# A change to a kernel

A Trainium2 kernel in raw Bass. Each change is traced through the code before it is run; then its result is given, and at the end why.

## The inputs

From the reference program:

~~~python
kernel_name = 'mk_cond_resid_d2_seqx_r4_6b2098'
_drawn_inputs = setup_inputs
def setup_inputs(seed: int=0):
    np.random.seed(seed)
    _w = jnp.asarray
    def _rec_inputs():
        import jax
        import jax.numpy as jnp
        _rk = jax.random.key(seed)
        x = -0.0003929 + 0.9999 * jax.random.normal(jax.random.fold_in(_rk, 1), (128, 64, 256), jnp.float32)
        _lenS = 64 - jax.random.randint(jax.random.fold_in(_rk, 7), (128,), 0, max(1, 64 // 4) + 1, jnp.int32)
        _lenS2 = 64 - jax.random.randint(jax.random.fold_in(_rk, 8), (128,), 0, max(1, 64 // 4) + 1, jnp.int32)
        itok_B_0_2 = jax.random.randint(jax.random.fold_in(_rk, 11), (128,), 0, 3, jnp.int32)
        condB_zX = jax.random.uniform(jax.random.fold_in(_rk, 12), (128,), jnp.float32, 0.0, 0.983423)
        condB_zY = jax.random.uniform(jax.random.fold_in(_rk, 13), (128,), jnp.float32, 0.0, 0.979075)
        condB_zR = jax.random.uniform(jax.random.fold_in(_rk, 14), (128,), jnp.float32, 0.0, 0.9968)
        return (x, itok_B_0_2, condB_zX, condB_zY, condB_zR)
    x, itok_B_0_2, condB_zX, condB_zY, condB_zR = _rec_inputs()
    def _L0_cond_setup():
        import jax, jax.numpy as jnp
        import numpy as np
        B, S, D, F, E = (8, 512, 256, 1024, 5)
        def _dense(x, wi_, wo_):
            return jax.nn.relu(x @ wi_) @ wo_
        key = jax.random.key(seed)
        ks = jax.random.split(key, 9)
        sc = 0.02
        return {'hidden_states': jax.random.normal(ks[0], (B, S, D), jnp.float32), 'type_label': jax.random.randint(ks[1], (B,), 0, E, jnp.int32), 'wi': jax.random.normal(ks[2], (E, D, F), jnp.float32) * sc, 'wo': jax.random.normal(ks[3], (E, F, D), jnp.float32) * sc, 'swi': jax.random.normal(ks[4], (2, D, F), jnp.float32) * sc, 'swo': jax.random.normal(ks[5], (2, F, D), jnp.float32) * sc, 'g1': jax.random.normal(ks[6], (3 * D, D), jnp.float32) * sc, 'g2': jax.random.normal(ks[7], (D, 3), jnp.float32) * sc}
    _L0_cond_all = _L0_cond_setup()
    _L0_cond_in = {k: v for k, v in _L0_cond_all.items() if k in ('wi', 'wo', 'swi', 'swo', 'g1', 'g2')}
    del _L0_cond_all
    def _L1_cond_setup():
        import jax, jax.numpy as jnp
        import numpy as np
        key = jax.random.key(seed)
        k1, k2, k3, k4 = jax.random.split(key, 4)
        B, H, W = (64, 256, 256)
        return {'y': jax.random.uniform(k1, (B, H, W), dtype=jnp.float32), 'zX': jax.random.uniform(k2, (B, 1), dtype=jnp.float32), 'zY': jax.random.uniform(k3, (B, 1), dtype=jnp.float32), 'zR': jax.random.uniform(k4, (B, 1), dtype=jnp.float32), 'dx': 1, 'dy': 1}
    _L1_cond_all = _L1_cond_setup()
    _L1_cond_in = {k: v for k, v in _L1_cond_all.items() if k in ()}
    del _L1_cond_all
    return {'x': x, 'itok_B_0_2': itok_B_0_2, 'condB_zX': condB_zX, 'condB_zY': condB_zY, 'condB_zR': condB_zR, 'L0_cond_wi': _L0_cond_in['wi'], 'L0_cond_wo': _L0_cond_in['wo'], 'L0_cond_swi': _L0_cond_in['swi'], 'L0_cond_swo': _L0_cond_in['swo'], 'L0_cond_g1': _L0_cond_in['g1'], 'L0_cond_g2': _L0_cond_in['g2']}
def setup_inputs(seed=0):
    import zlib
    import numpy as np
    out = dict(_drawn_inputs(seed))
    spreads = {}
    factors = {'L0_cond_g1': 8.0, 'L0_cond_g2': 8.0}
    for name, (base, spread) in spreads.items():
        noise = np.random.default_rng([zlib.crc32(name.encode()), seed]).standard_normal(out[name].shape)
        drawn = base * np.exp(spread * noise) if base else spread * noise
        out[name] = jnp.asarray(drawn.astype(out[name].dtype))
    for name, factor in factors.items():
        out[name] = (out[name] * factor).astype(out[name].dtype)
    return out
~~~

## The kernel

This version passes the check below. Parts that the changes do not touch are left out, as marked.

~~~python
from contextlib import ExitStack
import concourse.bass as bass
from concourse import mybir
F32 = mybir.dt.float32
F32R = mybir.dt.float32r
I32 = mybir.dt.int32
ALU = mybir.AluOpType
ACT = mybir.ActivationFunctionType
AX_X = mybir.AxisListType.X
NS, S, D, F, E = 128, 64, 256, 1024, 5
NC = F // 128
NBIG, NSMALL = 14, 7
NU = NBIG + NSMALL
NSLOT = 8 * NBIG + 4 * NSMALL
NT = NS // 8
RING = 4
NH = 4
LAG = 2
POOL_CUTS = {(0, 2), (0, 3), (1, 0), (1, 1), (1, 2), (1, 3)}
ROWS_AT = 3
class Count:
    def __init__(self, sem):
        self.sem = sem
        self.n = 0
    def up(self, k=1):
        self.n += k
        return self.n
def cond_resid_program(nc, x, itok, zx, zy, zr, wi, wo, swi, swo, g1, g2, out):
    eo_d = nc.dram_tensor("eo_scratch", (NS + NSLOT, S, D), F32, kind="Internal").ap()
    ctx = ExitStack()
    with ctx:
        def sb(name, shape, dt=F32, c=ctx):
            return c.enter_context(nc.sbuf_tensor(name, shape, dt))
        def sem(name):
            return Count(ctx.enter_context(nc.semaphore(name)))
        SWH = [sb(f"swh{i}", [128, 2, F], F32R) for i in range(2)]
        SWL = [sb(f"swl{i}", [128, 2, F], F32R) for i in range(2)]
        SWO = [sb(f"swo{i}", [128, NC, 2 * D], F32R) for i in range(2)]
        HH = sb("hh", [128, NH, 512], F32R)
        HL = sb("hl", [128, NH, 512], F32R)
        XH = [sb(f"xh{i}", [128, 2, 512], F32R) for i in range(2)]
        XL = [sb(f"xl{i}", [128, 2, 512], F32R) for i in range(2)]
        XS = [sb(f"xs{i}", [128, 4, D]) for i in range(2)]
        EO = [sb(f"eo{i}", [128, 4, D]) for i in range(2)]
        ident = sb("ident", [128, 128])
        ltri = sb("ltri", [128, 128])
        ones = sb("ones", [128, 128])
        rowi = sb("rowi", [128, NSLOT])
        b8 = sb("b8", [128, 128])
        outdef = sb("outdef", [1, NSLOT])
        pid = sb("pid", [128, 3], I32)
        pidf = sb("pidf", [128, 3])
        mask16 = sb("mask16", [128, NT])
        itk = sb("itk", [128, 1], I32)
        cols = sb("cols", [128, 3])
        tmp = sb("tmp", [128, 24])
        oneh = sb("oneh", [128, E])
        ci = sb("ci", [128, 3, E], I32)
        rows6 = sb("rows6", [128, 6, E])
# ... lines 60 to 64 left out
        tab = sb("tab", [1, 3, NSLOT], I32)
        S01 = sb("s01", [128, 2, D])
        gT = sb("gT", [128, 6, 128])
        g2s = sb("g2s", [128, 2, 3])
        sm = sb("sm", [128, 12])
        vals = sb("vals", [128, 6])
        wx = sb("wx", [128, 6, NT])
        WB = sb("wb", [128, 6, NT])
        NZ = sb("nz", [128, NT])
        C2 = sb("c2", [128, NT])
        with ExitStack() as early:
            EWH = [sb(f"ewh{i}", [128, 2, F], F32R, early) for i in range(2)]
            EWL = [sb(f"ewl{i}", [128, 2, F], F32R, early) for i in range(2)]
            EWO = [sb(f"ewo{i}", [128, NC, 2 * D], F32R, early) for i in range(2)]
            RW = [sb(f"rw{i}", [128, 1024], F32, early) for i in range(4)]
        EI = [sb(f"ei{i}", [128, 4, D]) for i in range(2)]
        Y = [sb(f"y{i}", [128, 6, D]) for i in range(2)]
        SS = sb("ss", [128, 4, D])
        QQ = sb("qq", [128, 4, D])
        OT = [sb(f"ot{i}", [128, 4, D]) for i in range(2)]
        g1s = sb("g1s", [128, 6, D])
        E0 = sb("e0", [128, D])
        z1 = sb("z1", [128, 2, 128])
        selb = sb("selb", [128, 128])
        ring = [ctx.enter_context(nc.psum_tensor(f"ring{i}", [128, 512], F32)) for i in range(RING)]
        acc = [ctx.enter_context(nc.psum_tensor(f"acc{i}", [128, 512], F32)) for i in range(4)]
        s_rp = sem("s_rp")
        s_ra = sem("s_ra")
        s_rf = sem("s_rf")
        s_h = sem("s_h")
        s_ap = sem("s_ap")
        s_aa = sem("s_aa")
        s_af = sem("s_af")
        s_ws = [sem(f"s_ws{i}") for i in range(4)]
        s_wx = [sem(f"s_wx{i}") for i in range(4)]
        s_wa = sem("s_wa")
        s_wd = sem("s_wd")
        s_wp = sem("s_wp")
        s_x = [sem(f"s_x{i}") for i in range(2)]
        s_st = [sem(f"s_st{i}") for i in range(2)]
# ... lines 105 to 114 left out
        pe, act, dve, sp, pool = [], [], [], [], []
        def wait(q, s, n):
            if n > 0:
                q.append(lambda e: e.wait_ge(s.sem, n))
        def vstep(fn, *waits):
            for s, n in waits:
                wait(dve, s, n)
            wait(dve, s_v, s_v.n)
            dve.append(lambda e: fn(e).then_inc(s_v.sem, 1))
            return s_v.up()
        def item_pe(fn, *waits):
            r = s_rp.n
            bank = ring[r % RING]
            wait(pe, s_rf, r - RING + 1)
            for s, n in waits:
                wait(pe, s, n)
            pe.append(lambda e: fn(e, bank).then_inc(s_rp.sem, 1))
            s_rp.up()
            return r
        def pool_step(fn):
            pool.append(lambda e: fn(e).then_inc(s_p.sem, 1))
            return s_p.up()
# ... lines 137 to 149 left out
        v_const = pool_step(lambda e: e.iota(outdef[:], [[1, NSLOT]], base=NS, channel_multiplier=0,
                                             allow_small_or_imprecise_dtypes=True))
        def dma(q, s, to, of, *waits):
            for w, n in waits:
                wait(q, w, n)
            q.append(lambda e: e.dma_start(to, of).then_inc(s.sem, 16))
            return s.up(16)
# ... lines 157 to 160 left out
        def perm_part1():
            T = lambda i: tmp[:, i:i + 1]
            vstep(lambda e: e.memset(cols[:, 1:2], 1.0))
            vstep(lambda e: e.memset(rows6[:, 3:5, 0:1], 0.0))
            vstep(lambda e: e.tensor_scalar(pid[:, 1:2], pid[:, 0:1], 7, None, ALU.bitwise_and), (s_p, v_pid))
            vstep(lambda e: e.tensor_scalar(pid[:, 2:3], pid[:, 0:1], 3, None, ALU.logical_shift_right))
            vstep(lambda e: e.tensor_copy(pidf[:], pid[:]))
            vstep(lambda e: e.tensor_copy(cols[:, 0:1], pidf[:, 0:1]))
            vstep(lambda e: e.tensor_copy(T(0), itk[:]), (s_it, 16))
            vstep(lambda e: e.tensor_scalar(T(1), T(0), 0.0, float(E), ALU.is_lt, ALU.mult))
            vstep(lambda e: e.tensor_tensor(T(2), T(0), T(1), ALU.add))
            vstep(lambda e: e.tensor_scalar(cols[:, 2:3], T(2), 0.0, float(E - 1), ALU.max, ALU.min))
            return vstep(lambda e: e.tensor_scalar(oneh[:], rowi[:, 0:E], cols[:, 2:3], None, ALU.is_equal),
                         (s_p, v_row))
        def perm_part2(r):
            bank = ring[r % RING]
            T = lambda i: tmp[:, i:i + 1]
            wait(dve, s_rp, r + 1)
            vstep(lambda e: e.tensor_copy(rows6[:, 5, :], bank[:, 0:E]))
            wait(dve, s_v, s_v.n)
            dve.append(lambda e: e.tensor_scalar(ci[:, 0, :], bank[:, E:2 * E], 3.0, None, ALU.add)
                       .then_inc(s_rf.sem, 1))
            s_rf.up()
            steps = []
            def later(fn, *waits):
                steps.append(lambda: vstep(fn, *waits))
            later(lambda e: e.tensor_scalar(ci[:, 1, :], ci[:, 0, :], 2, None, ALU.logical_shift_right),
                  (s_rf, s_rf.n))
# ... lines 189 to 212 left out
            return steps
        def piece_src(a, b, p):
            if p < 2:
                return a[:, :, p * 512:(p + 1) * 512]
            return b[:, (p - 2) * 4:(p - 1) * 4, :]
        def wi_view(a):
            return a.rearrange("(k p) f -> p k f", p=128)
        def wo_view(b):
            return b.rearrange("(c p) d -> p c d", p=128)
        def raw(p):
            return RW[p][:].rearrange("q (k f) -> q k f", k=2) if p < 2 else \
                RW[p][:].rearrange("q (c d) -> q c d", c=4)
        def load_piece(ws, p, src):
            return dma(sp, s_ws[p], raw(p), src, *([cut[ws - 1, p]] if ws else []))
        cut = {}
        def cut_piece(ws, p, wt, free):
            wh, wl, woc = wt
            if p < 2:
                hi, lo = wh[:, :, p * 512:(p + 1) * 512], wl[:, :, p * 512:(p + 1) * 512]
            else:
                hi, lo = woc[:, (p - 2) * 4:(p - 1) * 4, 0:D], woc[:, (p - 2) * 4:(p - 1) * 4, D:2 * D]
            wait(act, *((s_ws[p], 16 * (ws + 1)) if ws < 2 else (s_wx[p], 16 * (ws - 1))))
            wait(act, s_ap, free)
            act.append(lambda e: e.activation(hi, raw(p), ACT.Copy).then_inc(s_wa.sem, 1))
            q, s = (pool, s_wp) if (ws, p) in POOL_CUTS else (dve, s_wd)
            wait(q, s_wa, s_wa.up())
            q.append(lambda e: e.tensor_tensor(lo, raw(p), hi.bitcast(F32), ALU.subtract).then_inc(s.sem, 1))
            cut[ws, p] = (s, s.up())
        xt_item = {}
        xt_free = {}
        def transpose_items(tile, kind):
            slot = tile % 2
            src = XS[slot]
            hi, lo = XH[slot], XL[slot]
            def item(blocks):
                def go(e, bank):
                    for k, j, c in blocks:
                        m = e.transpose(bank[:, c:c + 128], src[:, j, k * 128:(k + 1) * 128], ident[:])
                    return m
                def run():
                    r = item_pe(go, (s_x[slot], tile_x[tile]), (s_p, v_ident))
                    bank = ring[r % RING]
                    if kind == "big":
                        k = blocks[0][0]
                        h_, l_, ps = hi[:, k, :], lo[:, k, :], bank[:]
                    elif kind == "small":
                        h_, l_ = hi[:, :, 0:256], lo[:, :, 0:256]
                        ps = bank[:].rearrange("p (k n) -> p k n", k=2)
                    else:
                        h_, l_ = hi[:, :, 0:256], lo[:, :, 0:256]
                        ps = bank[:].rearrange("p (k n) -> p k n", k=2)
                    wait(act, s_rp, max(r + 1, xt_free.get(tile - 2, 0)))
                    act.append(lambda e: e.activation(h_, ps, ACT.Copy).then_inc(s_ra.sem, 1))
                    wait(dve, s_ra, s_ra.up())
                    dve.append(lambda e: e.tensor_tensor(l_, ps, h_.bitcast(F32), ALU.subtract)
                               .then_inc(s_rf.sem, 1))
                    s_rf.up()
                    assert s_rf.n == r + 1
                    xt_item[tile] = r
                return run
            if kind == "big":
                return [item([(k, j, j * 128) for j in range(4)]) for k in range(2)]
            if kind == "small":
                return [item([(k, j, k * 256 + j * 128) for k in range(2) for j in range(2)])]
            return [item([(k, 0, k * 256 + j * 128) for k in range(2) for j in range(2)])]
        passes = []
        passes.append(dict(kind="pre", tile=0, nb=1, n=256, w=(SWH[0], SWL[0], SWO[0]), ws=0, i=0))
        passes.append(dict(kind="pre", tile=0, nb=1, n=256, w=(SWH[1], SWL[1], SWO[1]), ws=1, i=1))
        for u in range(NU):
            big = u < NBIG
            passes.append(dict(kind="exp", tile=1 + u, nb=4 if big else 2, n=512 if big else 256,
                               w=(EWH[u % 2], EWL[u % 2], EWO[u % 2]), ws=2 + u, i=u))
        for t in range(NT):
            for b in range(2):
                passes.append(dict(kind="sh", tile=1 + NU + t, nb=4, n=512,
                                   w=(SWH[b], SWL[b], SWO[b]), ws=b, i=t, b=b))
        kind_of = {0: "pre"}
        for q in passes[2:]:
            kind_of[q["tile"]] = "small" if q["n"] == 256 else "big"
        chunks = [(n, c) for n in range(len(passes)) for c in range(NC)]
        item_of = {}
        bank_free = [0] * 4
        acc_up = {}
        h_free = {}
        st_val = {}
        y_free = {}
        def first_product(g):
            n, c = chunks[g]
            q = passes[n]
            wh, wl, _ = q["w"]
            xh, xl = XH[q["tile"] % 2], XL[q["tile"] % 2]
            w = q["n"]
            def go(e, bank):
                cs = slice(c * 128, (c + 1) * 128)
                for k in range(2):
                    e.matmul(bank[:, 0:w], wh[:, k, cs], xh[:, k, 0:w], start=(k == 0), stop=False)
                    e.matmul(bank[:, 0:w], wh[:, k, cs], xl[:, k, 0:w], start=False, stop=False)
                    m = e.matmul(bank[:, 0:w], wl[:, k, cs], xh[:, k, 0:w], start=False, stop=(k == 1))
                return m
            r = item_pe(go, cut[q["ws"], c // 4], (s_rf, xt_item[q["tile"]] + 1))
            item_of[g] = r
            if c == NC - 1:
                xt_free[q["tile"]] = r + 1
        def take_h(g):
            n, c = chunks[g]
            q = passes[n]
            w = 128 if q["kind"] == "pre" else q["n"]
            r = item_of[g]
            bank = ring[r % RING]
            hh, hl = HH[:, g % NH, 0:w], HL[:, g % NH, 0:w]
            wait(act, s_rp, r + 1)
            wait(act, *h_free.get(g - NH, (s_h, 0)))
            act.append(lambda e: e.activation(hh, bank[:, 0:w], ACT.Relu).then_inc(s_ra.sem, 1))
            wait(dve, s_ra, s_ra.up())
            dve.append(lambda e: e.scalar_tensor_tensor(hl, bank[:, 0:w], 0.0, hh.bitcast(F32), ALU.max,
                                                        ALU.subtract).then_inc(s_rf.sem, 1))
            s_rf.up()
            assert s_rf.n == r + 1
        def second_product(g):
            n, c = chunks[g]
            q = passes[n]
            woc = q["w"][2]
            wait(pe, s_rf, item_of[g] + 1)
            wait(pe, *cut[q["ws"], 2 + c // 4])
            for j in range(q["nb"]):
                js = slice(j * 128, (j + 1) * 128)
                if c == 0:
                    wait(pe, s_af, bank_free[j])
                last = (c == NC - 1)
                def go(e, j=j, js=js, last=last):
                    e.matmul(acc[j][:, 0:2 * D], HH[:, g % NH, js], woc[:, c, :], start=(c == 0), stop=False)
                    m = e.matmul(acc[j][:, D:2 * D], HL[:, g % NH, js], woc[:, c, 0:D], start=False, stop=last)
                    if last:
                        m.then_inc(s_ap.sem, 1)
                    elif j == q["nb"] - 1:
                        m.then_inc(s_h.sem, 1)
                pe.append(go)
                if last:
                    acc_up[n, j] = s_ap.up()
            h_free[g] = (s_ap, s_ap.n) if last else (s_h, s_h.up())
        def evacuate(n):
            q = passes[n]
            for j in range(q["nb"]):
                if q["kind"] == "pre":
                    dst, scale = S01[:, q["i"], :], None
                elif q["kind"] == "exp":
                    dst, scale = EO[q["i"] % 2][:, j, :], None
                    if j == 0 and q["i"] >= 2:
                        wait(act, s_st[q["i"] % 2], st_val[q["i"] - 2])
                else:
                    dst, scale = EO[q["b"]][:, j, :], WB[:, 1 + q["b"], q["i"]:q["i"] + 1]
                    if j == 0:
                        if q["i"] == 0:
                            wait(act, s_st[q["b"]], s_st[q["b"]].n)
                            wait(act, s_rf, wb_item + 1)
                        else:
                            wait(act, s_v, u_free[q["i"] - 1, q["b"]])
                wait(act, s_ap, acc_up[n, j])
                if scale is None:
                    act.append(lambda e, j=j, dst=dst: e.activation(dst, acc[j][:, 0:D], ACT.Copy)
                               .then_inc(s_aa.sem, 1))
                else:
                    act.append(lambda e, j=j, dst=dst, scale=scale: e.activation(
                        dst, acc[j][:, 0:D], ACT.Copy, scale=scale).then_inc(s_aa.sem, 1))
                wait(dve, s_aa, s_aa.up())
                if scale is None:
                    dve.append(lambda e, j=j, dst=dst: e.tensor_tensor(dst, acc[j][:, D:2 * D], dst, ALU.add)
                               .then_inc(s_af.sem, 1))
                else:
                    dve.append(lambda e, j=j, dst=dst, scale=scale: e.scalar_tensor_tensor(
                        dst, acc[j][:, D:2 * D], scale, dst, ALU.mult, ALU.add).then_inc(s_af.sem, 1))
                bank_free[j] = s_af.up()
            q["done"] = s_af.n
        u_free = {}
        wb_item = None
        y_done = {}
        regs = {}
        def table_value(e, q, k, row, slot, hi):
            e.reg_load(regs[q][k], tab[0:1, row, slot:slot + 1])
            return e.snap(regs[q][k], min_val=0, max_val=hi)
        def slots_of(u):
            return (8 * u, 8) if u < NBIG else (8 * NBIG + 4 * (u - NBIG), 4)
        def load_unit_weights(u):
            s0, _ = slots_of(u)
            def go(e):
                v = table_value(e, "pool", 0, 2, s0, E - 1)
                a = wi[bass.ds(v, 1), :, :].rearrange("a (k p) f -> p (a k) f", p=128)
                b = wo[bass.ds(v, 1), :, :].rearrange("a (c p) d -> p (a c) d", p=128)
                for p in (0, 2, 1, 3):
                    e.wait_ge(need[p][0].sem, need[p][1])
                    e.dma_start(raw(p), piece_src(a, b, p)).then_inc(s_wx[p].sem, 16)
            need = [cut[1 + u, p] for p in range(4)]
            for p in range(4):
                s_wx[p].up(16)
            pool.append(go)
        def load_unit_x(u):
            tile = 1 + u
            s0, k = slots_of(u)
            slot = tile % 2
            if tile >= 2:
                wait(sp, s_rp, xt_item[tile - 2] + 1)
            def go(e):
                for b in range(k):
                    v = table_value(e, "sp", b % 4, 0, s0 + b, NS - 1)
                    e.dma_start(XS[slot][b:128:k, 0:k // 2, :],
                                x[bass.ds(v, 1), :, :].rearrange("a (p j) d -> (a p) j d", p=128 // k)) \
                        .then_inc(s_x[slot].sem, 16)
            sp.append(go)
            tile_x[tile] = s_x[slot].up(16 * k)
        def store_unit(u):
            s0, k = slots_of(u)
            wait(sp, s_af, passes[2 + u]["done"])
            def go(e):
                for b in range(k):
                    v = table_value(e, "sp", b % 4, 1, s0 + b, NS + NSLOT - 1)
                    e.dma_start(eo_d[bass.ds(v, 1), :, :].rearrange("a (p j) d -> (a p) j d", p=128 // k),
                                EO[u % 2][b:128:k, 0:k // 2, :]).then_inc(s_st[u % 2].sem, 16)
            sp.append(go)
            st_val[u] = s_st[u % 2].up(16 * k)
        def load_tile_x(t):
            tile = 1 + NU + t
            waits = [(s_rp, xt_item[tile - 2] + 1)]
            if t >= 2:
                waits.append((s_v, y_free[t - 2]))
            tile_x[tile] = dma(sp, s_x[tile % 2], XS[tile % 2][:].rearrange("p j d -> p (j d)"),
                               x[8 * t:8 * t + 8, :, :].rearrange("b (p j) d -> p b (j d)", j=4), *waits)
        ei_val = {}
        def load_tile_eo(t):
            waits = [(s_v, y_free[t - 2])] if t >= 2 else []
            ei_val[t] = dma(sp, s_ei[t % 2], EI[t % 2][:].rearrange("p j d -> p (j d)"),
                            eo_d[8 * t:8 * t + 8, :, :].rearrange("b (p j) d -> p b (j d)", j=4), *waits)
        def gate_transposes(dst0, srcs, *waits):
            def go(e, bank):
                for a, src in enumerate(srcs):
                    m = e.transpose(bank[:, a * 128:(a + 1) * 128], src, ident[:])
                return m
            r = item_pe(go, *waits)
            bank = ring[r % RING]
            n = len(srcs)
            wait(dve, s_rp, r + 1)
            dve.append(lambda e: e.tensor_copy(gT[:, dst0:dst0 + n, :].rearrange("p a n -> p (a n)"),
                                               bank[:, 0:n * 128]).then_inc(s_rf.sem, 1))
            s_rf.up()
        def gate_hidden():
            def go(e, bank):
                for m in range(2):
                    for k in range(6):
                        i = e.matmul(bank[:, m * 128:(m + 1) * 128], g1s[:, k, m * 128:(m + 1) * 128],
                                     gT[:, k, :], start=(k == 0), stop=(k == 5))
                return i
            r = item_pe(go, (s_rf, s_rf.n), (s_g, 32))
            bank = ring[r % RING]
            wait(dve, s_rp, r + 1)
            dve.append(lambda e: e.tensor_scalar(z1[:].rearrange("p a n -> p (a n)"), bank[:, 0:256], 0.0,
                                                 None, ALU.max).then_inc(s_rf.sem, 1))
            s_rf.up()
        def gate_softmax():
            def go(e, bank):
                for m in range(2):
                    i = e.matmul(bank[:, 0:3], z1[:, m, :], g2s[:, m, :], start=(m == 0), stop=(m == 1))
                return i
            r = item_pe(go, (s_rf, s_rf.n))
            bank = ring[r % RING]
            wait(dve, s_rp, r + 1)
            wait(dve, s_v, s_v.n)
            dve.append(lambda e: e.tensor_copy(sm[:, 0:3], bank[:, 0:3]).then_inc(s_rf.sem, 1))
            s_rf.up()
            vstep(lambda e: e.tensor_reduce(sm[:, 3:4], sm[:, 0:3], AX_X, ALU.max), (s_rf, s_rf.n))
            v = vstep(lambda e: e.tensor_scalar(sm[:, 4:5], sm[:, 3:4], -1.0, None, ALU.mult))
            wait(act, s_v, v)
            act.append(lambda e: e.activation(sm[:, 5:8], sm[:, 0:3], ACT.Exp, bias=sm[:, 4:5])
                       .then_inc(s_q.sem, 1))
# ... lines 485 to 490 left out
        def gate_masks():
            vstep(lambda e: e.tensor_scalar(mask16[:], rowi[:, 0:NT], pidf[:, 2:3], None, ALU.is_equal))
            vstep(lambda e: e.tensor_scalar(selb[:], b8[:], pidf[:, 1:2], None, ALU.is_equal))
            for a in range(3, 6):
                vstep(lambda e, a=a: e.tensor_scalar(wx[:, a, :], mask16[:], vals[:, a:a + 1], None, ALU.mult),
                      (s_z, 48))
        def gate_spread(v):
# ... lines 498 to 500 left out
            bank = ring[r % RING]
            wait(dve, s_rp, r + 1)
            dve.append(lambda e: e.tensor_copy(WB[:].rearrange("p a t -> p (a t)"), bank[:, 0:6 * NT])
                       .then_inc(s_rf.sem, 1))
            s_rf.up()
            vstep(lambda e: e.tensor_scalar(NZ[:], WB[:, 5, :], -1.0, None, ALU.mult), (s_rf, s_rf.n))
# ... lines 507 to 510 left out
        def inner(t):
            return Y[t % 2][:, 1:5, :]
        def residual(t):
            tile = 1 + NU + t
            sc = WB[:, 0, t:t + 1]
            y_free[t] = vstep(lambda e: e.scalar_tensor_tensor(
                inner(t), EI[t % 2][:], sc, XS[tile % 2][:], ALU.mult, ALU.add),
                (s_ei[t % 2], ei_val[t]), (s_x[tile % 2], tile_x[tile]))
        def add_u(t, b):
            v = vstep(lambda e: e.tensor_tensor(inner(t), inner(t), EO[b][:], ALU.add), (s_af, s_af.n))
            u_free[t, b] = v
            y_done[t] = v
        hal = {}
        def halos(t):
            y = Y[t % 2]
            dma(sp, s_hal[t % 2], y[8:128, 0, :], y[0:120, 4, :], (s_v, y_done[t]))
            dma(sp, s_hal[t % 2], y[0:120, 5, :], y[8:128, 1, :])
            dma(sp, s_hal[t % 2], y[0:8, 0, :], y[0:8, 2, :])
            hal[t] = dma(sp, s_hal[t % 2], y[120:128, 5, :], y[120:128, 3, :])
        def lap_x(t):
            y = inner(t)
            vstep(lambda e: e.tensor_tensor(SS[:, :, 1:D - 1], y[:, :, 0:D - 2], y[:, :, 2:D], ALU.add))
            vstep(lambda e: e.tensor_scalar(SS[:, :, 0:D:D - 1], y[:, :, 1:D:D - 3], 2.0, None, ALU.mult))
            wait(act, s_v, y_done[t])
            if t >= 1:
                wait(act, s_v, q_free[t - 1])
            act.append(lambda e: e.activation(QQ[:], y, ACT.Identity, scale=NZ[:, t:t + 1],
                                              bias=C2[:, t:t + 1]).then_inc(s_q.sem, 1))
            q_val[t] = s_q.up()
        q_val, q_free, out_val, o_done = {}, {}, {}, {}
        def react(t):
            vstep(lambda e: e.tensor_tensor(QQ[:], QQ[:], inner(t), ALU.mult), (s_q, q_val[t]))
        def add_x(t):
            vstep(lambda e: e.scalar_tensor_tensor(QQ[:], SS[:], WB[:, 3, t:t + 1], QQ[:], ALU.mult, ALU.add))
        def lap_y(t):
            y = Y[t % 2]
            vstep(lambda e: e.tensor_tensor(SS[:], y[:, 0:4, :], y[:, 2:6, :], ALU.add),
                  (s_hal[t % 2], hal[t]))
        def finish(t):
            ot = OT[t % 2]
            waits = [(s_out[t % 2], out_val[t - 2])] if t >= 2 else []
            v = vstep(lambda e: e.scalar_tensor_tensor(ot[:], SS[:], WB[:, 4, t:t + 1], QQ[:], ALU.mult, ALU.add),
                      *waits)
            q_free[t] = v
            o_done[t] = v
        def store_tile(t):
            out_val[t] = dma(sp, s_out[t % 2], out[8 * t:8 * t + 8, :, :].rearrange("b (p j) d -> p b (j d)", j=4),
                             OT[t % 2][:].rearrange("p j d -> p (j d)"), (s_v, o_done[t]))
        first = len(passes) - 2 * NT
        for p in (0, 2, 1, 3):
            load_piece(0, p, piece_src(wi_view(swi[0]), wo_view(swo[0]), p))
        v_oneh = perm_part1()
        def counts(e, bank):
            e.matmul(bank[:, 0:E], ltri[:], oneh[:], start=True, stop=True)
            return e.matmul(bank[:, E:2 * E], ones[:], oneh[:], start=True, stop=True)
        def rows(e, bank):
            e.matmul(bank[0:1, 0:NSLOT], cols[:, 0:1], msel[:], start=True, stop=True)
            e.matmul(bank[0:1, NSLOT:2 * NSLOT], cols[:, 1:2], msel[:], start=True, stop=True)
            return e.matmul(bank[0:1, 2 * NSLOT:3 * NSLOT], cols[:, 2:3], msel[:], start=True, stop=True)
        r = item_pe(counts, (s_v, v_oneh), (s_p, v_ltri))
        steps = perm_part2(r)
        def some(k):
            for _ in range(min(k, len(steps))):
                steps.pop(0)()
        for run in transpose_items(0, "pre"):
            run()
        some(3)
        cut_piece(0, 0, passes[0]["w"], 0)
        some(4)
        cut_piece(0, 2, passes[0]["w"], 0)
        some(3)
        gate_v = None
        G = len(chunks)
        for g in range(G + LAG):
            n, c = chunks[g] if g < G else (len(passes), g - G)
            q = passes[n] if n < len(passes) else dict(kind="end", i=NT)
            if n == 0 and c == ROWS_AT:
                assert not steps
                r = item_pe(rows, (s_v, s_v.n))
                bank = ring[r % RING]
                vstep(lambda e, bank=bank: e.tensor_copy(rowf[:].rearrange("p a n -> p (a n)"),
                                                         bank[0:1, 0:2 * NSLOT]), (s_rp, r + 1))
                dve.append(lambda e, bank=bank: e.tensor_copy(tab[:, 2, :], bank[0:1, 2 * NSLOT:3 * NSLOT])
                           .then_inc(s_rf.sem, 1))
                s_rf.up()
                vstep(lambda e: e.tensor_copy(tab[:, 0, :], rowf[:, 0, :]))
                for eng in (sp, pool):
                    wait(eng, s_rf, s_rf.n)
                    wait(eng, s_v, s_v.n)
                vstep(lambda e: e.scalar_tensor_tensor(rowf[:, 1, :], rowf[:, 1, :], 0.5, outdef[:],
# ... lines 601 to 606 left out
                dma(sp, s_g, g2s[:], g2.rearrange("(k p) d -> p k d", p=128))
                wait(sp, s_v, tab_v)
            last_tile = 1 + NU + NT - 1
            if q["kind"] != "end" and not (q["kind"] == "pre" and q["i"] == 0) and \
                    not (q["kind"] == "sh" and q["b"] == 0) and q["tile"] < last_tile:
# ... lines 612 to 619 left out
            if n == first:
# ... lines 621 to 624 left out
                if c == 7:
                    gate_hidden()
            if n == first + 1 and c == 0:
                gate_v = gate_softmax()
            if n == first + 1 and c == 1:
                wb_item = gate_spread(gate_v)
            if g < G:
                first_product(g)
                take_h(g)
                if n == 0:
                    some(5)
            if g >= LAG:
                second_product(g - LAG)
                if chunks[g - LAG][1] == NC - 1:
                    evacuate(chunks[g - LAG][0])
            if n == 0 and c == 0:
                cut_piece(0, 1, passes[0]["w"], 0)
            if n == 0 and c == 1:
                cut_piece(0, 3, passes[0]["w"], 0)
                for p in (0, 2, 1, 3):
                    load_piece(1, p, piece_src(wi_view(swi[1]), wo_view(swo[1]), p))
            if n == 0 and c in (2, 3, 4, 5):
                cut_piece(1, (0, 2, 1, 3)[c - 2], passes[1]["w"], 0)
            if n == 0 and c == 6:
                load_unit_weights(0)
            if 1 <= n < 1 + NU:
                u = n - 1
                when = {2: 0, 3: 2, 5: 1, 6: 3} if u else {5: 0, 7: 2}
                if c in when:
                    free = acc_up[u, passes[u]["nb"] - 1] if u >= 2 else 0
                    cut_piece(2 + u, when[c], passes[n + 1]["w"], free)
            if 2 <= n < 2 + NU:
                u = n - 2
                if c == 0:
# ... lines 659 to 664 left out
                if c == 7 and u + 2 < NU:
                    load_unit_weights(u + 2)
            if n == first and c == 2:
                store_unit(NU - 1)
                for a in range(2):
                    wait(sp, s_st[a], s_st[a].n)
                dma(sp, s_e0, E0[:], eo_d[0:NS, 0, :])
                dma(sp, s_g, g1s[:], g1.rearrange("(k p) d -> p k d", p=128))
                load_tile_eo(0)
            if n == 2 and c in (1, 2):
                cut_piece(2, 2 * c - 1, passes[2]["w"], 0)
                if c == 2:
                    load_unit_weights(1)
            if q["kind"] in ("sh", "end"):
                t = q["i"]
                if q["kind"] == "sh" and q["b"] == 1:
                    if c == 2:
                        residual(t)
                    if c == 3:
# ... lines 684 to 711 left out
        for a in range(2):
            wait(sp, s_out[a], s_out[a].n)
        block = ctx.enter_context(nc.Block())
        @block.sync
        def _(e):
            regs["sp"] = [e.alloc_register(f"sample{k}") for k in range(4)]
            for f in sp:
                f(e)
        @block.tensor
        def _(e):
            for f in pe:
                f(e)
        @block.scalar
        def _(e):
            for f in act:
                f(e)
        @block.vector
        def _(e):
            for f in dve:
                f(e)
        @block.gpsimd
        def _(e):
            regs["pool"] = [e.alloc_register("expert")]
            for f in pool:
                f(e)
_INS = ["x", "itok_B_0_2", "condB_zX", "condB_zY", "condB_zR", "L0_cond_wi", "L0_cond_wo", "L0_cond_swi",
        "L0_cond_swo", "L0_cond_g1", "L0_cond_g2"]
def kernel(**inputs):
# ... lines 740 to 744 left out
    for name in _INS:
        a = np.ascontiguousarray(inputs[name])
        arrays[f"in_{name}"] = a
        args.append(nc.dram_tensor(f"in_{name}", a.shape, mybir.dt.from_np(a.dtype), kind="ExternalInput").ap())
    args.append(nc.dram_tensor("out_0", (NS, S, D), F32, kind="ExternalOutput").ap())
# ... lines 750 to 753 left out
~~~

## The check

Each version is built for the chip and then run in the instruction-level simulator with its race detector on. The run must end, and the outputs must be finite and agree with the reference within bounds. A version can fail by a data race, a semaphore race, a deadlock, NaN or inf, wrong values, a read of memory that it has not written, or a refusal by the build. The simulator fills memory that was never written with NaN and refuses most reads of bytes that still belong to an earlier tile.

## Change 1, to the kernel above

~~~diff
--- before.py
+++ after.py
@@ -16,7 +16,9 @@
 RING = 4
 NH = 4
 LAG = 2
-POOL_CUTS = {(0, 2), (0, 3), (1, 0), (1, 1), (1, 2), (1, 3)}
+CUTS = {(0, 0): (0, 0), (0, 2): (0, 2), (0, 3): (0, 1), (0, 5): (0, 3), (0, 6): (1, 0), (0, 7): (1, 2),
+        (1, 3): (1, 1), (1, 4): (2, 0), (1, 6): (2, 2), (1, 5): (1, 3)}
+POOL_CUTS = {(0, 0), (0, 2)}
 ROWS_AT = 3
 class Count:
     def __init__(self, sem):
@@ -40,6 +42,8 @@
         HL = sb("hl", [128, NH, 512], F32R)
         XH = [sb(f"xh{i}", [128, 2, 512], F32R) for i in range(2)]
         XL = [sb(f"xl{i}", [128, 2, 512], F32R) for i in range(2)]
+        XF = sb("xf", [128, 2, 128])
+        HF = sb("hf", [128, NH, 128])
         XS = [sb(f"xs{i}", [128, 4, D]) for i in range(2)]
         EO = [sb(f"eo{i}", [128, 4, D]) for i in range(2)]
         ident = sb("ident", [128, 128])
@@ -50,7 +54,6 @@
         outdef = sb("outdef", [1, NSLOT])
         pid = sb("pid", [128, 3], I32)
         pidf = sb("pidf", [128, 3])
-        mask16 = sb("mask16", [128, NT])
         itk = sb("itk", [128, 1], I32)
         cols = sb("cols", [128, 3])
         tmp = sb("tmp", [128, 24])
@@ -68,7 +71,6 @@
         g2s = sb("g2s", [128, 2, 3])
         sm = sb("sm", [128, 12])
         vals = sb("vals", [128, 6])
-        wx = sb("wx", [128, 6, NT])
         WB = sb("wb", [128, 6, NT])
         NZ = sb("nz", [128, NT])
         C2 = sb("c2", [128, NT])
@@ -86,6 +88,8 @@
         E0 = sb("e0", [128, D])
         z1 = sb("z1", [128, 2, 128])
         selb = sb("selb", [128, 128])
+        wx = sb("wx", [128, 6, NT])
+        mask16 = sb("mask16", [128, NT])
         ring = [ctx.enter_context(nc.psum_tensor(f"ring{i}", [128, 512], F32)) for i in range(RING)]
         acc = [ctx.enter_context(nc.psum_tensor(f"acc{i}", [128, 512], F32)) for i in range(4)]
         s_rp = sem("s_rp")
@@ -219,11 +223,21 @@
             return a.rearrange("(k p) f -> p k f", p=128)
         def wo_view(b):
             return b.rearrange("(c p) d -> p c d", p=128)
-        def raw(p):
-            return RW[p][:].rearrange("q (k f) -> q k f", k=2) if p < 2 else \
-                RW[p][:].rearrange("q (c d) -> q c d", c=4)
+        def raw(ws, p):
+            flat = EO[p // 2][:].rearrange("q j d -> q (j d)") if (ws, p) in ((1, 0), (1, 2)) else RW[p][:]
+            return flat.rearrange("q (k f) -> q k f", k=2) if p < 2 else \
+                flat.rearrange("q (c d) -> q c d", c=4)
+        def raw_free(ws, p):
+            if ws == 0 or (ws, p) in ((1, 0), (1, 2)):
+                return []
+            old = ws - 2 if ws == 2 and p in (0, 2) else ws - 1
+            waits = [cut[old, p]]
+            if old < 2:
+                g = 8 * old + (3 if p in (0, 2) else 7)
+                waits.append((s_rp, item_of[g] + 1) if p < 2 else h_free[g])
+            return waits
         def load_piece(ws, p, src):
-            return dma(sp, s_ws[p], raw(p), src, *([cut[ws - 1, p]] if ws else []))
+            return dma(sp, s_ws[p], raw(ws, p), src, *raw_free(ws, p))
         cut = {}
         def cut_piece(ws, p, wt, free):
             wh, wl, woc = wt
@@ -233,10 +247,10 @@
                 hi, lo = woc[:, (p - 2) * 4:(p - 1) * 4, 0:D], woc[:, (p - 2) * 4:(p - 1) * 4, D:2 * D]
             wait(act, *((s_ws[p], 16 * (ws + 1)) if ws < 2 else (s_wx[p], 16 * (ws - 1))))
             wait(act, s_ap, free)
-            act.append(lambda e: e.activation(hi, raw(p), ACT.Copy).then_inc(s_wa.sem, 1))
+            act.append(lambda e: e.activation(hi, raw(ws, p), ACT.Copy).then_inc(s_wa.sem, 1))
             q, s = (pool, s_wp) if (ws, p) in POOL_CUTS else (dve, s_wd)
             wait(q, s_wa, s_wa.up())
-            q.append(lambda e: e.tensor_tensor(lo, raw(p), hi.bitcast(F32), ALU.subtract).then_inc(s.sem, 1))
+            q.append(lambda e: e.tensor_tensor(lo, raw(ws, p), hi.bitcast(F32), ALU.subtract).then_inc(s.sem, 1))
             cut[ws, p] = (s, s.up())
         xt_item = {}
         xt_free = {}
@@ -252,12 +266,16 @@
                 def run():
                     r = item_pe(go, (s_x[slot], tile_x[tile]), (s_p, v_ident))
                     bank = ring[r % RING]
+                    xt_item[tile] = r
+                    if kind == "pre":
+                        wait(dve, s_rp, r + 1)
+                        dve.append(lambda e: e.tensor_copy(XF[:].rearrange("p k n -> p (k n)"), bank[:, 0:256])
+                                   .then_inc(s_rf.sem, 1))
+                        s_rf.up()
+                        return
                     if kind == "big":
                         k = blocks[0][0]
                         h_, l_, ps = hi[:, k, :], lo[:, k, :], bank[:]
-                    elif kind == "small":
-                        h_, l_ = hi[:, :, 0:256], lo[:, :, 0:256]
-                        ps = bank[:].rearrange("p (k n) -> p k n", k=2)
                     else:
                         h_, l_ = hi[:, :, 0:256], lo[:, :, 0:256]
                         ps = bank[:].rearrange("p (k n) -> p k n", k=2)
@@ -268,16 +286,15 @@
                                .then_inc(s_rf.sem, 1))
                     s_rf.up()
                     assert s_rf.n == r + 1
-                    xt_item[tile] = r
                 return run
             if kind == "big":
                 return [item([(k, j, j * 128) for j in range(4)]) for k in range(2)]
             if kind == "small":
                 return [item([(k, j, k * 256 + j * 128) for k in range(2) for j in range(2)])]
-            return [item([(k, 0, k * 256 + j * 128) for k in range(2) for j in range(2)])]
+            return [item([(k, 0, k * 128) for k in range(2)])]
         passes = []
-        passes.append(dict(kind="pre", tile=0, nb=1, n=256, w=(SWH[0], SWL[0], SWO[0]), ws=0, i=0))
-        passes.append(dict(kind="pre", tile=0, nb=1, n=256, w=(SWH[1], SWL[1], SWO[1]), ws=1, i=1))
+        passes.append(dict(kind="pre", tile=0, nb=1, n=128, w=(SWH[0], SWL[0], SWO[0]), ws=0, i=0))
+        passes.append(dict(kind="pre", tile=0, nb=1, n=128, w=(SWH[1], SWL[1], SWO[1]), ws=1, i=1))
         for u in range(NU):
             big = u < NBIG
             passes.append(dict(kind="exp", tile=1 + u, nb=4 if big else 2, n=512 if big else 256,
@@ -309,6 +326,15 @@
                     e.matmul(bank[:, 0:w], wh[:, k, cs], xl[:, k, 0:w], start=False, stop=False)
                     m = e.matmul(bank[:, 0:w], wl[:, k, cs], xh[:, k, 0:w], start=False, stop=(k == 1))
                 return m
+            def plain(e, bank):
+                rw = raw(n, c // 4)
+                for k in range(2):
+                    m = e.matmul(bank[:, 0:128], rw[:, k, c % 4 * 128:(c % 4 + 1) * 128], XF[:, k, :],
+                                 start=(k == 0), stop=(k == 1))
+                return m
+            if q["kind"] == "pre":
+                item_of[g] = item_pe(plain, (s_ws[c // 4], ws_up[n, c // 4]), (s_rf, xt_item[0] + 1))
+                return
             r = item_pe(go, cut[q["ws"], c // 4], (s_rf, xt_item[q["tile"]] + 1))
             item_of[g] = r
             if c == NC - 1:
@@ -316,9 +342,16 @@
         def take_h(g):
             n, c = chunks[g]
             q = passes[n]
-            w = 128 if q["kind"] == "pre" else q["n"]
+            w = q["n"]
             r = item_of[g]
             bank = ring[r % RING]
+            if q["kind"] == "pre":
+                wait(dve, s_rp, r + 1)
+                wait(dve, *h_free.get(g - NH, (s_h, 0)))
+                dve.append(lambda e: e.tensor_scalar(HF[:, g % NH, :], bank[:, 0:128], 0.0, None, ALU.max)
+                           .then_inc(s_rf.sem, 1))
+                s_rf.up()
+                return
             hh, hl = HH[:, g % NH, 0:w], HL[:, g % NH, 0:w]
             wait(act, s_rp, r + 1)
             wait(act, *h_free.get(g - NH, (s_h, 0)))
@@ -333,13 +366,19 @@
             q = passes[n]
             woc = q["w"][2]
             wait(pe, s_rf, item_of[g] + 1)
-            wait(pe, *cut[q["ws"], 2 + c // 4])
+            pre = q["kind"] == "pre"
+            wait(pe, *((s_ws[2 + c // 4], ws_up[n, 2 + c // 4]) if pre else cut[q["ws"], 2 + c // 4]))
             for j in range(q["nb"]):
                 js = slice(j * 128, (j + 1) * 128)
                 if c == 0:
                     wait(pe, s_af, bank_free[j])
                 last = (c == NC - 1)
                 def go(e, j=j, js=js, last=last):
+                    if pre:
+                        m = e.matmul(acc[0][:, 0:D], HF[:, g % NH, :], raw(n, 2 + c // 4)[:, c % 4, :],
+                                     start=(c == 0), stop=last)
+                        m.then_inc(s_ap.sem if last else s_h.sem, 1)
+                        return
                     e.matmul(acc[j][:, 0:2 * D], HH[:, g % NH, js], woc[:, c, :], start=(c == 0), stop=False)
                     m = e.matmul(acc[j][:, D:2 * D], HL[:, g % NH, js], woc[:, c, 0:D], start=False, stop=last)
                     if last:
@@ -352,11 +391,16 @@
             h_free[g] = (s_ap, s_ap.n) if last else (s_h, s_h.up())
         def evacuate(n):
             q = passes[n]
+            if q["kind"] == "pre":
+                wait(dve, s_ap, acc_up[n, 0])
+                dve.append(lambda e: e.tensor_copy(S01[:, q["i"], :], acc[0][:, 0:D]).then_inc(s_af.sem, 1))
+                bank_free[0] = q["done"] = s_af.up()
+                return
             for j in range(q["nb"]):
-                if q["kind"] == "pre":
-                    dst, scale = S01[:, q["i"], :], None
-                elif q["kind"] == "exp":
+                if q["kind"] == "exp":
                     dst, scale = EO[q["i"] % 2][:, j, :], None
+                    if j == 0 and q["i"] < 2:
+                        wait(act, *cut[1, 2 * q["i"]])
                     if j == 0 and q["i"] >= 2:
                         wait(act, s_st[q["i"] % 2], st_val[q["i"] - 2])
                 else:
@@ -392,17 +436,18 @@
             return e.snap(regs[q][k], min_val=0, max_val=hi)
         def slots_of(u):
             return (8 * u, 8) if u < NBIG else (8 * NBIG + 4 * (u - NBIG), 4)
-        def load_unit_weights(u):
+        def load_unit_weights(u, which=(0, 2, 1, 3)):
             s0, _ = slots_of(u)
             def go(e):
                 v = table_value(e, "pool", 0, 2, s0, E - 1)
                 a = wi[bass.ds(v, 1), :, :].rearrange("a (k p) f -> p (a k) f", p=128)
                 b = wo[bass.ds(v, 1), :, :].rearrange("a (c p) d -> p (a c) d", p=128)
-                for p in (0, 2, 1, 3):
-                    e.wait_ge(need[p][0].sem, need[p][1])
-                    e.dma_start(raw(p), piece_src(a, b, p)).then_inc(s_wx[p].sem, 16)
-            need = [cut[1 + u, p] for p in range(4)]
-            for p in range(4):
+                for p, waits in need:
+                    for w, n in waits:
+                        e.wait_ge(w.sem, n)
+                    e.dma_start(raw(2 + u, p), piece_src(a, b, p)).then_inc(s_wx[p].sem, 16)
+            need = [(p, raw_free(2 + u, p)) for p in which]
+            for p in which:
                 s_wx[p].up(16)
             pool.append(go)
         def load_unit_x(u):
@@ -557,8 +602,11 @@
             out_val[t] = dma(sp, s_out[t % 2], out[8 * t:8 * t + 8, :, :].rearrange("b (p j) d -> p b (j d)", j=4),
                              OT[t % 2][:].rearrange("p j d -> p (j d)"), (s_v, o_done[t]))
         first = len(passes) - 2 * NT
-        for p in (0, 2, 1, 3):
-            load_piece(0, p, piece_src(wi_view(swi[0]), wo_view(swo[0]), p))
+        ws_up = {}
+        def load_shared(i, p):
+            ws_up[i, p] = load_piece(i, p, piece_src(wi_view(swi[i]), wo_view(swo[i]), p))
+        for i, p in ((0, 0), (0, 2), (0, 1), (0, 3), (1, 0), (1, 2)):
+            load_shared(i, p)
         v_oneh = perm_part1()
         def counts(e, bank):
             e.matmul(bank[:, 0:E], ltri[:], oneh[:], start=True, stop=True)
@@ -574,11 +622,7 @@
                 steps.pop(0)()
         for run in transpose_items(0, "pre"):
             run()
-        some(3)
-        cut_piece(0, 0, passes[0]["w"], 0)
         some(4)
-        cut_piece(0, 2, passes[0]["w"], 0)
-        some(3)
         gate_v = None
         G = len(chunks)
         for g in range(G + LAG):
@@ -632,24 +676,22 @@
                 first_product(g)
                 take_h(g)
                 if n == 0:
-                    some(5)
+                    some(7)
             if g >= LAG:
                 second_product(g - LAG)
                 if chunks[g - LAG][1] == NC - 1:
                     evacuate(chunks[g - LAG][0])
-            if n == 0 and c == 0:
-                cut_piece(0, 1, passes[0]["w"], 0)
-            if n == 0 and c == 1:
-                cut_piece(0, 3, passes[0]["w"], 0)
-                for p in (0, 2, 1, 3):
-                    load_piece(1, p, piece_src(wi_view(swi[1]), wo_view(swo[1]), p))
-            if n == 0 and c in (2, 3, 4, 5):
-                cut_piece(1, (0, 2, 1, 3)[c - 2], passes[1]["w"], 0)
-            if n == 0 and c == 6:
-                load_unit_weights(0)
+            if (n, c) in CUTS:
+                ws, p = CUTS[n, c]
+                cut_piece(ws, p, passes[ws]["w"], 0)
+            if n == 0 and c == NC - 1:
+                load_shared(1, 1)
+                load_unit_weights(0, (0, 2))
+            if n == 1 and c == 1:
+                load_shared(1, 3)
             if 1 <= n < 1 + NU:
                 u = n - 1
-                when = {2: 0, 3: 2, 5: 1, 6: 3} if u else {5: 0, 7: 2}
+                when = {2: 0, 3: 2, 5: 1, 6: 3} if u else {}
                 if c in when:
                     free = acc_up[u, passes[u]["nb"] - 1] if u >= 2 else 0
                     cut_piece(2 + u, when[c], passes[n + 1]["w"], free)
@@ -671,10 +713,12 @@
                 dma(sp, s_e0, E0[:], eo_d[0:NS, 0, :])
                 dma(sp, s_g, g1s[:], g1.rearrange("(k p) d -> p k d", p=128))
                 load_tile_eo(0)
-            if n == 2 and c in (1, 2):
-                cut_piece(2, 2 * c - 1, passes[2]["w"], 0)
-                if c == 2:
-                    load_unit_weights(1)
+            if n == 2 and c == 1:
+                load_unit_weights(0, (1, 3))
+                cut_piece(2, 1, passes[2]["w"], 0)
+            if n == 2 and c == 2:
+                cut_piece(2, 3, passes[2]["w"], 0)
+                load_unit_weights(1)
             if q["kind"] in ("sh", "end"):
                 t = q["i"]
                 if q["kind"] == "sh" and q["b"] == 1:
~~~

### Trace

1. Hunks in order.
- `CUTS` is added and `POOL_CUTS` shrinks to (0,0),(0,2).
- `XF` [128,2,128] and `HF` [128,4,128] are added, both F32.
- `mask16` and `wx` move behind `selb`, over the early buffers.
- `raw(ws, p)` puts (1,0) in EO[0] and (1,2) in EO[1]. `raw_free` replaces the single cut wait.
- Pre transposes go to XF through DVE. Pre products become plain fp32 from raw, into HF and acc[0][:, 0:256]. Pre evacuation is one DVE copy.
- The evacuation of units 0 and 1 waits on cut[1,0] and cut[1,2].
- `load_unit_weights` takes `which`.
- Six shared loads are issued at the start, (1,1) and (1,3) later. The cut schedule and the `some` counts change.

2. Space, in bytes per partition.
- SWH, SWL, SWO are 65536; HH and HL 16384; XH and XL 16384; XS and EO 16384. That makes 114688.
- ident, ltri, ones, rowi, b8, outdef are 512·4+560·2 = 3168. pid through rows6 without mask16 are 336. tab 1680, S01 2048, gT 3072, g2s, sm, vals 96, WB, NZ, C2 512. Running total 125600.
- XF 1024 and HF 2048 give 128672. The early group is 16384+16384+32768+16384 = 81920, giving 210592.
- Against about 208 KiB (about 212,800), about 2,200 remain. Lines 60 to 64 are left out; rowf (at least 1120) and msel (likely 560) belong there. The total cannot be formed, so no overflow is shown.

3. Are the moved `wx` and `mask16` written while early buffers are live? The overlay order is EI 0, Y 8192, SS 20480, QQ 24576, OT 28672, g1s 36864, E0 43008, z1 44032, selb 45056, wx 45568, mask16 45952. EWO[0] spans 32768 to 49152, so selb and both moved tensors lie in it. `gate_masks` writes mask16, then selb, with only an s_v wait between, and s_v is DVE's own. Whatever orders selb behind the last PE read of EWO[0] also covers mask16, and the wx[3:6] writes follow. The call itself and part of gate_softmax are left out. Nothing printed makes the move worse.

4. `steps` count: the `some` calls formerly allowed up to 3+4+3, then 5 at each of c=0,1,2, which is 25. Now 4+7·3 = 25. `assert not steps` at c=3 sees the same number.

5. The plain product's operands. `rw` is F32 from RW or EO, XF is F32, and 128 output columns fit one bank. For k=0 and k=1 the start/stop pair is one group. XF is written by DVE from bank[:, 0:256], which the transposes fill at columns 0 and 128 from block j=0. The product waits on s_rf at xt_item[0]+1. All of HF[:, g%4, :] is written before the second product, by its wait on item_of[g]+1. Slot reuse waits on h_free[g-4]: for g=4 that is h_free[0], set by second_product(0) at g=2. No unwritten byte is read here.

6. Waits on the weight loads. `ws_up[0,0]` is 16: `load_piece` calls `dma(sp, s_ws[p], ...)`, which returns `s.up(16)`. The start-up loop is `for i, p in ((0, 0), (0, 2), (0, 1), (0, 3), (1, 0), (1, 2))`. The semaphore values are:
- (0,0): s_ws[0] to 16, target RW[0].
- (0,2): s_ws[2] to 16, target RW[2].
- (0,1) and (0,3): s_ws[1] and s_ws[3] to 16.
- (1,0): s_ws[0] to 32, target EO[0].
- (1,2): s_ws[2] to 32, target EO[1].

7. Does anything hold (1,0) until (0,0) has completed? In the earlier code the second load carried `cut[ws - 1, p]`, which came after the s_ws[p] wait at 16. Now `raw_free(1, 0)` meets `if ws == 0 or (ws, p) in ((1, 0), (1, 2)): return []`. The six loads are consecutive on SP with no wait between them, so both DMAs on s_ws[0] can be in flight together, and both on s_ws[2].

8. Who waits for 16 in the meantime? PE: `item_pe(plain, (s_ws[c // 4], ws_up[n, c // 4]), ...)` for g=0 waits s_ws[0] >= 16, and second_product(0) waits s_ws[2] >= 16. ACT: cut_piece(0,0) and (0,2) wait for 16 too. Each DMA adds its 16 as separate increments from up to 16 engines. The Trainium skill's DMA page states that with two DMAs in flight on one semaphore, a wait at the first's value can pass on the second's early completions, and that completion is not FIFO per issuing engine. With 12 increments from (0,0) and 4 from (1,0), the wait passes while part of RW[0] is missing. The two loads lying between them on the same queue order nothing. This suspicion stands: different increments can meet the wait.

9. Remaining loads. (1,1) is issued at n=0, c=7 and waits cut[0,1] (made at c=3) and item_of[7]+1, so s_ws[1] has reached 16 first. (1,3) at n=1, c=1 waits cut[0,3] and h_free[7], set by second_product(7) in that same iteration, g=9. Both are ordered.

10. Unit 0. Pieces 0 and 2 at n=0, c=7 wait cut[0,0], cut[0,2], item_of[3]+1 and h_free[3]. The cuts are on Pool, earlier in its queue, and depend only on ACT and s_ws. Pieces 1 and 3 at g=17 wait cut[1,1] (g=11), cut[1,3] (g=13), item 15 and h_free[15], just set. Their consumers, cut_piece(2,1) and (2,3), are appended afterwards, and s_wx counts 16 on each. No cycle appears, and every dictionary key exists before use.

11. EO reuse. exp unit 0 writes EO[0] after cut[1,0]; unit 1 writes EO[1] after cut[1,2]. The PE reads of pass 1 precede pass 2's matmuls, whose s_ap the evacuation awaits. Covered. XH[0] first serves tile 2 now, so the absent xt_free[0] costs nothing. acc[0] reuse is held by bank_free[0].

12. Weighing: the fault met first is the shared s_ws[0] and s_ws[2] at the very start, where a wait for 16 has increments of two unordered DMAs behind it. It comes from the issue pattern, not from rare timing. The data race on RW[0] is its consequence. Space is the lesser uncertainty. The forecast is a report of a semaphore race.

Verdict before the run: it fails with a semaphore race (chance of passing: 13 in 100).

### Result

The version failed with a semaphore race.

~~~text
SemaphoreRace: Activation (I-11221) waits for semaphore $107 s_ws0 >= 16, which can be met by SP (I-53) (incremented it to 16) and also by SP (I-57) (incremented it to 32): on hardware the wait may pass after either.
~~~

## Trying a fix

Steps 6 to 8 found it: (0,0) and (1,0) share s_ws[0]. In the message, I-53 and I-57 raise s_ws0 to 16 and 32, and Activation I-11221 waits for 16. Pieces (0,2) and (1,2) repeat this on s_ws[2]. Both early loads need semaphores of their own, which keeps them early.

~~~diff
--- before.py
+++ after.py
@@ -101,4 +101,5 @@
         s_af = sem("s_af")
         s_ws = [sem(f"s_ws{i}") for i in range(4)]
+        s_wsb = [sem(f"s_wsb{i}") for i in range(2)]
         s_wx = [sem(f"s_wx{i}") for i in range(4)]
         s_wa = sem("s_wa")
@@ -238,5 +239,6 @@
             return waits
         def load_piece(ws, p, src):
-            return dma(sp, s_ws[p], raw(ws, p), src, *raw_free(ws, p))
+            s = s_wsb[p // 2] if (ws, p) in ((1, 0), (1, 2)) else s_ws[p]
+            return s, dma(sp, s, raw(ws, p), src, *raw_free(ws, p))
         cut = {}
         def cut_piece(ws, p, wt, free):
@@ -246,5 +248,5 @@
             else:
                 hi, lo = woc[:, (p - 2) * 4:(p - 1) * 4, 0:D], woc[:, (p - 2) * 4:(p - 1) * 4, D:2 * D]
-            wait(act, *((s_ws[p], 16 * (ws + 1)) if ws < 2 else (s_wx[p], 16 * (ws - 1))))
+            wait(act, *(ws_up[ws, p] if ws < 2 else (s_wx[p], 16 * (ws - 1))))
             wait(act, s_ap, free)
             act.append(lambda e: e.activation(hi, raw(ws, p), ACT.Copy).then_inc(s_wa.sem, 1))
@@ -334,5 +336,5 @@
                 return m
             if q["kind"] == "pre":
-                item_of[g] = item_pe(plain, (s_ws[c // 4], ws_up[n, c // 4]), (s_rf, xt_item[0] + 1))
+                item_of[g] = item_pe(plain, ws_up[n, c // 4], (s_rf, xt_item[0] + 1))
                 return
             r = item_pe(go, cut[q["ws"], c // 4], (s_rf, xt_item[q["tile"]] + 1))
@@ -368,5 +370,5 @@
             wait(pe, s_rf, item_of[g] + 1)
             pre = q["kind"] == "pre"
-            wait(pe, *((s_ws[2 + c // 4], ws_up[n, 2 + c // 4]) if pre else cut[q["ws"], 2 + c // 4]))
+            wait(pe, *(ws_up[n, 2 + c // 4] if pre else cut[q["ws"], 2 + c // 4]))
             for j in range(q["nb"]):
                 js = slice(j * 128, (j + 1) * 128)
~~~

Each early load into EO now counts to 16 on its own semaphore, and PE and ACT take the matching pair from ws_up, so no wait has two candidate DMAs. Pieces (1,1) and (1,3) stay on s_ws behind cuts and PE reads. Two more semaphores are used and no SBUF. The remaining risk is a fault hidden so far: the space total, or the moved wx and mask16 in left-out lines. A pass is likelier than not. Chance of passing: 77 in 100.

The patched version passed the check.

The pass confirms the separate semaphores for (1,0) and (1,2), in the simulator only, as the patched version was not run on a chip. The patch cures the fault and keeps all six start-up loads unheld, so no overlap or part of the change is given up. The forecast's risk, "the space total", was already settled: the failing version had reached the simulator and the patch adds no SBUF.

## Why change 1 failed

The deciding rule is in the Trainium skill's DMA page: two DMAs in flight on one semaphore can fill each other's count, so a wait for the first one's 16 is sound only if the second is ordered behind that wait or behind the first's completion. Before the change, `cut[ws - 1, p]` in `load_piece` gave that order, because the cut had itself waited for 16. `return []` in `raw_free` removed it for these two loads. A chip could therefore have read `RW[0]` or `RW[2]` before all of it landed (not run).

The trace in hindsight. The forecast was right, by the real cause; steps 6 to 8 decided it. One detail in step 8 is false: "The two loads lying between them". Three lie between: (0,2), (0,1), (0,3) before (1,0), and (0,1), (0,3), (1,0) before (1,2). The total 210592 bytes, the 25 that the `some` calls allow, and g=17 for unit 0's late pieces recount. Step 2 left the sum open on unseen lines, partly guessing `msel`'s size; the program reached the simulator, so space sufficed. Step 3 rested on left-out lines of the gate code. The patched version's pass supports the closings of steps 3, 5 and 9 to 11 in the simulator only.

To carry over. When a buffer move lets a DMA drop its wait for an earlier DMA's consumer, check whether both still raise the same semaphore: if they do, give one of them a semaphore of its own, or order the later DMA after every wait for the first one's value or after the first one's completion.
